# A change to a kernel

A Trainium2 kernel in Tile. Each change is traced through the code before it is run; then its result is given, and at the end why.

## The inputs

The reference program's inputs, by name, type and shape:

~~~text
x: float32 [6250, 256]
src: int32 [200000]
dst: int32 [200000]
L0_gnn_W: float32 [256, 256]
L0_gnn_b: float32 [256]
L0_mix_Wqkv: float32 [768, 256]
L0_mix_ln1_g: float32 [256]
L0_mix_ln1_b: float32 [256]
L0_mix_W1: float32 [256, 256]
L0_mix_b1: float32 [256]
L0_mix_W2: float32 [256, 256]
L0_mix_b2: float32 [256]
L0_mix_ln2_g: float32 [256]
L0_mix_ln2_b: float32 [256]
L0_ffn_gate_w: float32 [256, 8]
L0_ffn_gate_b: float32 [8]
L0_ffn_w1: float32 [8, 256, 1024]
L0_ffn_b1: float32 [8, 1024]
L0_ffn_w2: float32 [8, 1024, 256]
L0_ffn_b2: float32 [8, 256]
~~~

## The kernel

This version passes the check below. Parts that the changes do not touch are left out, as marked.

~~~python
from contextlib import ExitStack
import concourse.bass as bass
import concourse.tile as tile
from concourse import mybir
from concourse._compat import with_exitstack
F32 = mybir.dt.float32
BF16 = mybir.dt.bfloat16
I32 = mybir.dt.int32
U16 = mybir.dt.uint16
AF = mybir.ActivationFunctionType
OP = mybir.AluOpType
AX = mybir.AxisListType
PSUM = bass.MemoryType.PSUM
DRAM = bass.MemoryType.DRAM
P = 128
N_NODES = 6250
N_EDGES = 200000
D = 256
NB = 49
TAIL = N_NODES - (NB - 1) * P
NT = (N_EDGES + P - 1) // P
LAST = N_EDGES - (NT - 1) * P
NC = (NT + P - 1) // P
SE = 64
LP, LR = 125, 25
LN = 8
SN, ST = 112, 7
SW = 384
TRASH = 6400
AGR = TRASH + P
ND = (NB + 1) // 2
NDC = ND // 5
GN = 6
NG = 22
HID = NB * GN // 2
NGB = NB // 2
EB = 34
NGT = NGB * EB
NGC = (NGT + P - 1) // P
GB = 11
LAG = 8
SIDE = 0.56
NX = 6
FIRST = 1.2
ROW = 2 * D + 2
N_EXP = 8
DFF = 1024
CAP = 977
SLOTS = N_EXP * CAP
NCT = (CAP + P - 1) // P
EPS = 1e-5
FAR = 1.0e6
@with_exitstack
def graph_block_kernel(
    ctx: ExitStack,
    tc: tile.TileContext,
    x, src, dst, gnn_w, gnn_b, wqkv_t, ln1_g, ln1_b, w1_t, b1_c, w2_t, b2, ln2_g, ln2_b,
    gate_w, gate_b, fw1, fb1_c, fw2, fb2, out,
):
    nc = tc.nc
    V = nc.vector
    def rows(t):
        return P if t < NB - 1 else TAIL
    def node_rows(ap, t0, n):
        r = rows(t0)
        return ap[t0 * P:t0 * P + n * r, :].rearrange("(t p) d -> p t d", p=r)
    fours = [(t, 4) for t in range(0, NB - 1, 4)] + [(NB - 1, 1)]
    twos = [(t, 2) for t in range(0, NB - 1, 2)] + [(NB - 1, 1)]
    const = ctx.enter_context(tc.tile_pool(name="const", bufs=1))
    keep = ctx.enter_context(tc.tile_pool(name="keep", bufs=1))
    dram = ctx.enter_context(tc.tile_pool(name="dram", bufs=1, space=DRAM))
    def iota(pool, shape, name, pattern, base=0, mult=0, dtype=F32):
        o = pool.tile(shape, dtype, name=name)
        nc.gpsimd.iota(o, pattern=pattern, base=base, channel_multiplier=mult,
                       allow_small_or_imprecise_dtypes=True)
        return o
    g_dram = dram.tile([N_NODES, 3 * D], BF16, name="g_dram")
    agg = dram.tile([AGR, D], F32, name="agg")
    deg_dram = dram.tile([AGR, 1], F32, name="deg_dram")
    q_dram = dram.tile([len(twos), P, 2, 2 * P], F32, name="q_dram")
    xbuf = dram.tile([SLOTS, ROW], F32, name="xbuf")
    main = ExitStack()
    lists = main.enter_context(tc.tile_pool(name="lists", bufs=1))
    idx = lists.tile([P, NGC * P], I32, name="idx")
    rel = lists.tile([P, NGC * P], F32, name="rel")
    hiT = lists.tile([P, NDC, 2, 5 * NG], F32, name="hiT")
    loT = lists.tile([P, NDC, 2, 5 * NG], F32, name="loT")
    big = main.enter_context(tc.tile_pool(name="big", bufs=1))
    xs3 = big.tile([P, NB, 3 * D], BF16, name="xs3")
    xv = xs3.bitcast(F32)
    wpool = main.enter_context(tc.tile_pool(name="wts", bufs=1))
    mx = main.enter_context(tc.tile_pool(name="mx", bufs=1))
    mps = main.enter_context(tc.tile_pool(name="mmps", bufs=3, space=PSUM))
    early = ExitStack()
    raw = early.enter_context(tc.tile_pool(name="raw", bufs=1, side="right"))
    rwx = ExitStack()
    rw = rwx.enter_context(tc.tile_pool(name="raww", bufs=2, side="right"))
    rps = early.enter_context(tc.tile_pool(name="rawps", bufs=1, space=PSUM))
    kps = early.enter_context(tc.tile_pool(name="kvps", bufs=1, space=PSUM))
    LE = LR * SE
    dl = raw.tile([LP, LE], I32, name="dl")
    for p0, p1 in ((0, 32), (32, 64), (64, 96), (96, LP)):
        nc.sync.dma_start(dl[p0:p1], dst[p0 * LE:p1 * LE].rearrange("(p e) -> p e", e=LE))
    V.memset(xv[:, NB - 1, :], 0.0)
    def load_w(ap, o, name, pool=wpool):
        w = pool.tile([P, 2, o], F32, name=name)
        nc.sync.dma_start(w, ap.rearrange("(c p) o -> p c o", p=P))
        return w
    def load_x(t0, n):
        nc.sync.dma_start(xv[:rows(t0), t0:t0 + n, :D], node_rows(x, t0, n))
# ... lines 111 to 115 left out
    nx = raw.tile([LP, 1], I32, name="nx")
# ... lines 117 to 120 left out
    ident = const.tile([P, P], F32, name="ident")
    V.tensor_scalar(ident, jp, 0.0, None, op0=OP.is_equal)
    identb = const.tile([P, P], BF16, name="identb")
    V.tensor_copy(identb, ident)
    upto = const.tile([P, P], F32, name="upto")
    V.tensor_scalar(upto, jp, 0.0, None, op0=OP.is_ge)
    ones = const.tile([P, P], F32, name="ones")
    V.memset(ones, 1.0)
    pid = iota(const, [P, NB], "pid", [[P, NB]], mult=1)
    valid = const.tile([P, NB], F32, name="valid")
    V.tensor_scalar(valid, pid, float(N_NODES) - 0.5, None, op0=OP.is_lt)
    iota8 = iota(const, [P, N_EXP], "iota8", [[1, N_EXP]])
    iota8p = const.tile([P, N_EXP], F32, name="iota8p")
# ... lines 134 to 137 left out
    blank = raw.tile([P, nz, 2], F32, name="blank")
    V.memset(blank[:, :, 0:1], 0.0)
    V.memset(blank[:, :, 1:2].bitcast(I32), int(FAR))
    zeros = raw.tile([P, D], F32, name="zeros")
    V.memset(zeros, 0.0)
    mv = keep.tile([P, NB, 2], F32, name="mv")
    rstd = keep.tile([P, NB], F32, name="rstd")
    nmr = keep.tile([P, NB], F32, name="nmr")
    dinv = keep.tile([P, NB], F32, name="dinv")
    kvb = keep.tile([P, 2, 132], F32, name="kvb")
    base = keep.tile([P, N_EXP], F32, name="base")
    V.memset(base, 0.0)
    mstat = keep.tile([P, 6, 2], F32, name="mstat")
    V.memset(mstat, 1.0)
    def rsqrt(pool, o, v, add, name, bufs=1):
        r, w = v.shape
        def t(k):
            return pool.tile([P, w], F32, name=f"rs_{k}{name}", tag=f"rs_{k}{name}", bufs=bufs)[:r]
        h, s, y = t("h"), t("s"), t("y")
        V.tensor_scalar(h, v, add, -0.5, op0=OP.add, op1=OP.mult)
        V.tensor_scalar(y.bitcast(I32), h.bitcast(I32), -0.5, float(0x5F3759DF - 2 ** 22 - 2 ** 30),
                        op0=OP.mult, op1=OP.add)
        for k in range(3):
            V.tensor_mul(s, y, y)
            V.tensor_mul(s, s, h)
            V.scalar_tensor_tensor(o if k == 2 else y, s, 1.5, y, op0=OP.add, op1=OP.mult)
    def bank():
        return mps.tile([P, 512], F32, name="mm", tag="mm")
    def pair(tag, bufs, name):
        return mx.tile([P, 2, D], F32, name=name, tag=tag, bufs=bufs)
    def turn(s, r, n):
        tp = bank().rearrange("p (c m) -> p c m", c=2)
        for c in range(2):
            for i in range(n):
                nc.tensor.transpose(tp[:, c, i * r:(i + 1) * r], s[:r, i, c * P:(c + 1) * P], ident[:r, :r])
        return tp
    oneb = raw.tile([P, 1], BF16, name="oneb")
    V.memset(oneb, 1.0)
    nodef = iota(raw, [P, LN, ST], "nodef", [[1, LN], [LN * SN, ST]], mult=LN)
    negn = raw.tile([P, LN, ST], F32, name="negn")
# ... lines 178 to 180 left out
    p16 = raw.tile([P, 1], F32, name="p16")
# ... lines 182 to 185 left out
    grp2 = raw.tile([P, ST], F32, name="grp2")
    V.tensor_scalar(grp2, grp, 0.0, None, op0=OP.is_ge)
    V.scalar_tensor_tensor(grp, grp, 15.5, grp2, op0=OP.is_lt, op1=OP.mult)
    nxt = raw.tile([P, P], F32, name="nxt")
    V.tensor_scalar(nxt, jp, -1.0, None, op0=OP.is_equal)
    wrap = raw.tile([P, P], F32, name="wrap")
    V.tensor_scalar(wrap, jp, float(P - 1), None, op0=OP.is_equal)
    sel0 = raw.tile([P, P], F32, name="sel0")
# ... lines 194 to 197 left out
    nth = raw.tile([P, NGC], F32, name="nth")
    V.tensor_reduce(nth, past, AX.X, OP.add)
    rid = iota(raw, [P, NGC], "rid", [[P, NGC]], mult=1)
    goff = raw.tile([P, NGC], F32, name="goff")
    V.scalar_tensor_tensor(goff, nth, -float(EB), rid, op0=OP.mult, op1=OP.add)
    V.tensor_scalar(goff, goff, float(EB), float(P), op0=OP.add, op1=OP.mult)
    nfirst = raw.tile([P, NGC], F32, name="nfirst")
    V.tensor_scalar(nfirst, nth, 2.0 * P, -float(P), op0=OP.mult, op1=OP.add)
    gov = raw.tile([P, NGC], F32, name="gov")
# ... lines 207 to 209 left out
    selg = raw.tile([P, NG], F32, name="selg")
    V.tensor_scalar(selg, pg, pid[:, 0:1], None, op0=OP.is_equal)
    sel5 = raw.tile([P, 5, 5, NG], F32, name="sel5")
# ... lines 213 to 215 left out
    W = 5 * NG
    size = raw.tile([P, 1], F32, name="size")
    V.tensor_scalar(size, pid[:, 0:1], float(GN * (NG - 2)) - 0.5, -2.0, op0=OP.is_gt, op1=OP.mult)
    V.tensor_scalar(size, size, float(GN), None, op0=OP.add)
    hmask = raw.tile([P, 4, 32], F32, name="hmask")
    nc.gpsimd.iota(hmask, pattern=[[-32, 4], [0, 32]], base=0, channel_multiplier=1,
                   allow_small_or_imprecise_dtypes=True)
    hm2 = raw.tile([P, 4, 32], F32, name="hm2")
# ... lines 224 to 226 left out
    for i in range(2):
        va = raw.tile([P, 2, 129], F32, name=f"va{i}")
# ... lines 229 to 231 left out
    odd = raw.tile([P, 6], F32, name="odd")
    V.memset(odd, 0.0)
    def spread(ap, pool, name, n=D):
        w = pool.tile([P, n], F32, name=name)
        nc.sync.dma_start(w, bass.AP(tensor=ap.tensor, offset=ap.offset, ap=[[0, P], [1, n]]))
        return w
    def columns(ap, name):
        w = wpool.tile([P, 2], F32, name=name)
        nc.sync.dma_start(w, ap.rearrange("(c p) -> p c", p=P))
        return w
# ... lines 242 to 245 left out
    b1_s = wpool.tile([P, 2], F32, name="b1_s")
# ... lines 247 to 256 left out
    kv_ps = kps.tile([P, 2, 132], F32, name="kv_ps")
    cr_ps = rps.tile([P, 512], F32, name="cr_ps")
    sm_ps = rps.tile([P, 512], F32, name="sm_ps")
    one_by_one = (dst.rearrange("(n o) -> n o", o=1), src.rearrange("(n o) -> n o", o=1))
    begin = raw.tile([P, NB + 1], F32, name="begin")
    V.memset(begin[:, NB:], float(N_EDGES))
    normed_to = [0]
    def x_stats(t1):
        while normed_to[0] < t1:
            next(stats)
            yield
    def by_eights():
        for t0 in range(0, NB, 8):
            t1 = min(NB, t0 + 8)
            for t in range(t0, t1):
                r = rows(t)
                six = rw.tile([P, 6], F32, name="six", tag="six", bufs=4)
# ... lines 274 to 281 left out
    def four(name):
        t = mx.tile([P, 2 * ROW], F32, name=name, tag="slot", bufs=3)
        return t[:, :4 * D].rearrange("p (t d) -> p t d", d=D)
    def in_parts(t0, n, xs):
        r = rows(t0)
        part = [xs3[:r, t0:t0 + n, c * D:(c + 1) * D] for c in range(3)]
        nc.scalar.copy(part[0], xs[:r, :n, :])
        yield
        rest = four("rest")
        V.tensor_tensor(rest[:r, :n, :], xs[:r, :n, :], part[0], op=OP.subtract)
        yield
        nc.scalar.copy(part[1], rest[:r, :n, :])
        yield
        V.tensor_tensor(part[2], rest[:r, :n, :], part[1], op=OP.subtract)
    def row_weights():
        w = raw.tile([P, NB], F32, name="w", tag="w")
        V.tensor_mul(w, rstd, dinv)
        nb = raw.tile([P, NB], F32, name="nb", tag="nb")
        V.scalar_tensor_tensor(nb, mv[:, :, 0], -1.0, w, op0=OP.mult, op1=OP.mult)
        return w, nb
# ... lines 302 to 320 left out
    def all_of(g):
        for _ in g:
            pass
    found = {}
    def search():
        lastf = raw.tile([LP, LR], F32, name="lastf")
        V.tensor_copy(lastf, dl[:, SE - 1::SE])
        for g in range(LR):
            lt = rw.tile([LP, SN * ST], BF16, name="lt", tag="lt", bufs=2)
            V.tensor_scalar(lt, reps[:LP], lastf[:, g:g + 1], None, op0=OP.is_gt)
            for k in range(ST):
                nc.tensor.matmul(cr_ps[:SN, k:k + 1], lt[:, k * SN:(k + 1) * SN], oneb[:LP],
                                 start=(g == 0 and k == 0), stop=(g == LR - 1 and k == ST - 1))
            if g % 3 == 2:
                yield
        at0 = raw.tile([SN, ST], F32, name="at0")
        V.tensor_scalar(at0, cr_ps[:SN, :ST], float(SE), float(N_EDGES - SW), op0=OP.mult, op1=OP.min)
        at0i = raw.tile([SN, ST], I32, name="at0i")
        V.tensor_copy(at0i, at0)
        ers = []
        def window(k):
            er = rw.tile([SN, SW], I32, name="er", tag="er", bufs=4)
            nc.gpsimd.indirect_dma_start(
                out=er, out_offset=None, in_=one_by_one[0],
                in_offset=bass.IndirectOffsetOnAxis(ap=at0i[:, k:k + 1], axis=0))
            ers.append(er)
# ... lines 347 to 349 left out
        cnt = raw.tile([SN, LN, ST], F32, name="cnt")
        for k in range(0, ST, 2):
            for i in range(LN):
                jr = rw.tile([SN, SW], BF16, name="jr", tag="jr", bufs=1)
                V.tensor_scalar(jr, ers[k], nodef[:SN, i, k:k + 1], None, op0=OP.is_lt, op1=OP.add,
                                accum_out=cnt[:, i, k:k + 1])
                if k + 1 < ST:
                    ja = rw.tile([SN, SW], BF16, name="ja", tag="ja", bufs=1)
# ... lines 358 to 365 left out
        full = found["full"] = raw.tile([SN, ST], F32, name="full")
# ... lines 367 to 369 left out
        mask = raw.tile([SN, LN * ST, ST], F32, name="mask")
# ... lines 371 to 373 left out
        for i in range(LN):
            pick = rw.tile([P, P], F32, name="pick", tag="pick")
# ... lines 376 to 384 left out
        deg = raw.tile([P, NB], F32, name="deg")
# ... lines 386 to 388 left out
    def edge_lists():
        fb_ps = sm_ps[:, 64:64 + NGB]
        nc.tensor.matmul(fb_ps, sel0, begin[:, 1:2 * NGB:2], start=True, stop=True)
        fb = raw.tile([P, NGB], F32, name="fb")
        V.tensor_copy(fb, fb_ps)
        fd = raw.tile([P, NGB], F32, name="fd")
# ... lines 395 to 397 left out
        gst = raw.tile([P, NGC], F32, name="gst")
# ... lines 399 to 401 left out
        gsi = raw.tile([P, NGC], I32, name="gsi")
        V.tensor_scalar(gsi, gst, float(N_EDGES - P), None, op0=OP.min)
        picked = []
        for k, (v, w) in enumerate(((begin, NDC), (pid, NDC), (size, 1))):
# ... lines 406 to 409 left out
            t = raw.tile([P, w], F32, name=f"picked{k}")
# ... lines 411 to 413 left out
        ei = raw.tile([P, NDC], I32, name="ei")
        V.tensor_scalar(ei[:W], first[:W], float(N_EDGES - 2 * P), None, op0=OP.min)
        yield
        def gathered(c):
            return [rw.tile([P, P], I32, name=o, tag=o) for o in ("gd", "gs")]
        def fetch(tiles, r, at):
            for w, a in zip(tiles, one_by_one):
                nc.gpsimd.indirect_dma_start(out=w[:r], out_offset=None, in_=a,
                                             in_offset=bass.IndirectOffsetOnAxis(ap=at, axis=0))
        got = {}
        def ask(c):
            if c < NGC:
                got[c] = [rw.tile([P, P], I32, name=o, tag=o) for o in ("gd", "gs")]
                fetch(got[c], P, gsi[:, c:c + 1])
            elif c < NGC + NDC:
                d = c - NGC
                got[c] = [rw.tile([P, 2 * P], I32, name=o, tag=o) for o in ("wd", "ws")]
                fetch(got[c], W, ei[:W, d:d + 1])
        vend = found["vend"] = raw.tile([P, NDC], F32, name="vend")
# ... lines 433 to 437 left out
        for c in range(NGC):
            if c % 4 == 0:
                et = [rps.tile([P, 512], F32, name="et_ps", tag="et_ps", bufs=2) for _ in range(2)]
# ... lines 441 to 453 left out
        for c in range(NDC):
            wd, ws = got.pop(NGC + c)
            hs = rw.tile([P, 2 * P], I32, name="hs", tag="hs")
            kf = wd.bitcast(F32)
            V.tensor_scalar(kf[:W], wd[:W], node0[:W, c:c + 1], None, op0=OP.subtract)
            vl = rw.tile([P, 2 * P], F32, name="vl", tag="vl", bufs=1)
# ... lines 460 to 472 left out
            for v, o in ((kf, hiT), (lf, loT)):
                et_ps = rps.tile([P, 512], F32, name="et_ps", tag="et_ps", bufs=2)
# ... lines 475 to 480 left out
    def checked():
        hl = LE // 2
        for i, w in ((0, hl), (1, hl - 1)):
            sh = rw.tile([LP, hl], BF16, name="sh", tag="sh", bufs=1)
# ... lines 485 to 492 left out
        wide = raw.tile([1, NGB], F32, name="wide")
# ... lines 494 to 497 left out
    def first_chain():
# ... lines 499 to 502 left out
        live = True
        for f in fours:
            for _ in graph_rows(*f, w, nb, False):
                yield
                if live:
                    live = next(lists, "end") != "end"
        if live:
            yield from lists
        yield from checked()
    def blanks(t, n):
        r = min(P, SLOTS - t * P)
        slots = xbuf[t * P:t * P + n * r, :].rearrange("(t p) d -> p t d", p=r)
        for c in range(2):
            nc.sync.dma_start(slots[:, :, c * D:(c + 1) * D], zeros[:r].unsqueeze(1).to_broadcast([r, n, D]))
        nc.sync.dma_start(slots[:, :, 2 * D:], blank[:r, :n, :])
    def first_passes():
        NGR = len(twos)
        xts, xnts = {}, {}
        late = []
        def load(gi):
            if NX <= gi < NGR:
                t0, n = twos[gi]
                xts[gi] = pair("X", 4, "xt")
                nc.sync.dma_start(xts[gi][:rows(t0), :n, :], node_rows(x, t0, n))
        def normed(gi):
            t0, n = twos[gi]
            r = rows(t0)
            all_of(x_stats(t0 + n))
            xn = pair("S", 3, "xn")
            for i in range(n):
                v = xts[gi][:r, i, :] if gi >= NX else xv[:r, t0 + i, :D]
                nc.scalar.activation(xn[:r, i, :], v, AF.Identity,
                                     bias=nmr[:r, t0 + i:t0 + i + 1], scale=rstd[:r, t0 + i:t0 + i + 1])
            return xn
        def turned(gi, xn):
            t0, n = twos[gi]
            tp = turn(xn, rows(t0), n)
            xnts[gi] = pair("B", 4, "xnt")
            nc.scalar.copy(xnts[gi][:, :, :n * rows(t0)], tp[:, :, :n * rows(t0)])
        def outer(t, r, ek, va):
            for g in range(2):
                nc.tensor.matmul(kv_ps[:, g, :129], ek[:r, g * P:(g + 1) * P], va[:r, g, :],
                                 start=(t == 0 and g == 0), stop=(t == NB - 1 and g == 1))
        turned(0, normed(0))
        yield
        for gi in range(NGR):
# ... lines 549 to 568 left out
            for i in range(n):
# ... lines 570 to 573 left out
                ek = rw.tile([P, D], F32, name="ek", tag="ek", bufs=1)
                nc.scalar.activation(ek[:r], kp[:r, :D], AF.Exp)
                rk = rw.tile([P, D], F32, name="rk", tag="rk", bufs=1)
# ... lines 577 to 580 left out
                V.scalar_tensor_tensor(ek[:r], ek[:r], 1.0, rk[:r], op0=OP.min, op1=OP.add)
                if i == 0 and xn is not None:
                    turned(gi + 1, xn)
                late.append((t0 + i, r, ek, va))
                yield
                if i == 0 and n > 1:
                    outer(*late.pop())
            z0, z1 = (nz * k // (NGR - 1) for k in (gi, gi + 1))
# ... lines 589 to 591 left out
    with tc.manual_schedule():
        all_of(x_stats(8))
        V.tensor_add(lb_s, lb_s, b2_s)
        F, C = first_passes(), first_chain()
        f = c = 0
        live = [True, True]
        while any(live):
            if live[1]:
                live[1] = next(C, "end") != "end"
                c += 1
            while live[0] and (f < FIRST * c or not live[1]):
                live[0] = next(F, "end") != "end"
                f += 1
        for g in range(2):
# ... lines 606 to 609 left out
        bad = raw.tile([1, 1], F32, name="bad")
        V.tensor_reduce(bad, odd_ps[:1], AX.X, OP.add)
        badi = raw.tile([1, 1], I32, name="badi")
# ... lines 613 to 615 left out
    with tc.If(flag == 1):
        with tc.tile_pool(name="gp", bufs=1, side="right") as gp:
            def gbank(name, w=P):
                return rps.tile([P, 512], F32, name=name, tag="et_ps", bufs=2)[:, :w]
            di = gp.tile([P, NC, P], I32, name="di")
            si = gp.tile([P, NC, P], I32, name="si")
            nc.gpsimd.iota(di[:, NC - 1, :], pattern=[[1, P]], base=TRASH, channel_multiplier=0)
            V.memset(si[:, NC - 1, :], 0)
            for d, ap in ((di, dst), (si, src)):
                end = (NC - 1) * P * P
                nc.sync.dma_start(d[:, :NC - 1, :], ap[:end].rearrange("(c p e) -> p c e", p=P, e=P))
                w = (N_EDGES - end) // P
                nc.sync.dma_start(d[:w, NC - 1, :], ap[end:end + w * P].rearrange("(p e) -> p e", e=P))
                nc.sync.dma_start(d[w:w + 1, NC - 1, :LAST], ap[end + w * P:].rearrange("(p e) -> p e", p=1))
            nc.sync.dma_start(agg[N_NODES:N_NODES + 2 * P, :].rearrange("(t p) d -> p t d", p=P),
                              zeros.unsqueeze(1).to_broadcast([P, 2, D]))
            nc.sync.dma_start(agg[N_NODES + 2 * P:AGR, :], zeros[:AGR - N_NODES - 2 * P, :])
            trash = gp.tile([P, 1], F32, name="trash")
            V.tensor_scalar(trash, pid[:, 0:1], float(TRASH), None, op0=OP.add)
            dc = gp.tile([P, P], F32, name="dc")
            sc = gp.tile([P, P], I32, name="sc")
            def turned(c):
                for s, o in ((di, dc), (si, sc)):
                    cf = gp.tile([P, P], F32, name="cf", tag="dg")
                    V.tensor_copy(cf, s[:, c, :])
                    ct_ps = gbank("ct_ps")
                    nc.tensor.transpose(ct_ps, cf, ident)
                    V.tensor_copy(o, ct_ps)
            def merged(i):
                cur = gp.tile([P, 1], F32, name="cur", tag="cur")
                V.tensor_copy(cur, dc[:, bass.ds(i, 1)])
                dg = gp.tile([P, P], F32, name="dg", tag="dg")
# ... lines 648 to 650 left out
                eq = gp.tile([P, P], F32, name="eq", tag="eq")
                V.tensor_scalar(eq, rp_, cur, None, op0=OP.is_equal)
                fore = gp.tile([P, P], F32, name="fore", tag="fore")
                V.scalar_tensor_tensor(fore, jp, 0.0, eq, op0=OP.is_lt, op1=OP.mult)
                rep = gp.tile([P, 1], F32, name="rep", tag="rep")
                V.tensor_reduce(rep, fore, AX.X, OP.add)
                V.tensor_scalar(rep, rep, 0.0, None, op0=OP.is_equal)
                to = gp.tile([P, 1], F32, name="to", tag="to")
                V.tensor_scalar(to, cur, trash, rep, op0=OP.subtract, op1=OP.mult)
                V.tensor_scalar(to, to, trash, None, op0=OP.add)
                toi = gp.tile([P, 1], I32, name="toi", tag="toi")
# ... lines 662 to 664 left out
            for c in range(NC):
                turned(c)
                with tc.For_i(0, P, 1) as i:
                    eq, toi = merged(i)
                    ct = gp.tile([P, 1], F32, name="ct", tag="ct")
# ... lines 670 to 673 left out
            dg2 = gp.tile([P, AGR // P], F32, name="dg2")
# ... lines 675 to 679 left out
            for c in range(NC):
                turned(c)
                with tc.For_i(0, P, 1) as i:
                    eq, toi = merged(i)
                    gi = gp.tile([P, 1], I32, name="gi", tag="gi")
                    V.tensor_copy(gi, sc[:, bass.ds(i, 1)])
                    g3 = gp.tile([P, 3 * D], BF16, name="g3", tag="g3")
# ... lines 687 to 689 left out
                    eb = gp.tile([P, P], BF16, name="eb", tag="eb")
# ... lines 691 to 694 left out
                    sm = gp.tile([P, D], F32, name="smg", tag="smg")
# ... lines 696 to 707 left out
    with tc.tile_pool(name="ga", bufs=GB, side="right") as ga, \
            tc.tile_pool(name="de", bufs=2, side="right") as de, \
            tc.tile_pool(name="gaps", bufs=2, space=PSUM) as gps, \
            tc.tile_pool(name="deps", bufs=1, space=PSUM) as dps, \
            tc.tile_pool(name="bups", bufs=2, space=PSUM) as bps, \
            tc.manual_schedule():
        sums = {}
        there = set()
        scatters = []
        def put_sum(t, ps):
            gi = t // 2
            if gi not in sums:
                sums[gi] = pair("G", 3, "ag")
            nc.scalar.copy(sums[gi][:, t % 2, :], ps)
            there.add(t)
        def onehots(u, p):
            c, b = divmod(u, 5)
            o = []
            for g in (2 * p, 2 * p + 1):
                for h in range(2):
                    col = b * NG + g
                    lo = de.tile([P, P], BF16, name="lo", tag="lo", bufs=8)
                    V.tensor_scalar(lo, rowb, loT[:, c, h, col:col + 1], None, op0=OP.is_equal)
                    hi = de.tile([P, NB * GN], BF16, name="hi", tag="hi", bufs=8)
                    V.tensor_scalar(hi, hib, hiT[:, c, h, col:col + 1], None, op0=OP.is_equal)
                    o.append((lo, hi))
            return o
        def dense():
# ... lines 736 to 738 left out
            for u in range(ND + 1):
                for p in range(half):
                    if u >= 1 and p >= 1:
                        A = mats[u - 1]
                        if p == 1:
                            acc_ps = dps.tile([P, D], F32, name="ps_d", tag="ps_d")
                        for hi in range((p - 1) * NB // (half - 1), p * NB // (half - 1)):
                            for h in range(3):
                                nc.tensor.matmul(acc_ps, A[:, hi, :], xs3[:, hi, h * D:(h + 1) * D],
                                                 start=(hi == 0 and h == 0), stop=(hi == NB - 1 and h == 2))
                    coming = None
                    if u < ND:
                        if p == 0:
                            mats[u] = de.tile([P, NB, P], BF16, name="A", tag="A")
                        coming = (u, p, onehots(u, p))
                    if made is not None:
                        uu, pp, oh = made
                        for i in range(2):
                            g = 2 * pp + i
                            w = GN if g < NG - 2 else 4
                            at = GN * g if g < NG - 1 else P - 4
                            bp = bps.tile([P, 512], F32, name="bp", tag="bp")
                            for h in range(2):
                                lo, hi = oh[2 * i + h]
                                nc.tensor.matmul(bp[:, :NB * GN], lo, hi, start=(h == 0), stop=(h == 1))
                            nc.scalar.copy(mats[uu][:, :, at:at + w],
                                           bp[:, :NB * GN].rearrange("p (s k) -> p s k", k=GN)[:, :, :w])
                        if pp == half - 1:
                            V.tensor_tensor(mats[uu][:, 2 * uu, :], mats[uu][:, 2 * uu, :], identb, op=OP.add)
                    made = coming
                    if u >= 1 and p == half - 1:
                        put_sum(2 * (u - 1), acc_ps)
                    yield
        def gather():
            tiles = {}
            ps = None
            for j in range(NGT + LAG):
                if j < NGT:
                    gt = ga.tile([P, 3 * D], BF16, name="gt", tag="gt")
                    nc.gpsimd.indirect_dma_start(
                        out=gt, out_offset=None, in_=g_dram,
                        in_offset=bass.IndirectOffsetOnAxis(ap=idx[:, j:j + 1], axis=0))
                    oh = ga.tile([P, P], BF16, name="oh", tag="oh")
                    V.tensor_scalar(oh, rowb, rel[:, j:j + 1], None, op0=OP.is_equal)
                    tiles[j] = (gt, oh)
                i = j - LAG
                if i >= 0:
                    k, e = divmod(i, EB)
                    t = 2 * k + 1
                    if e == 0:
                        ps = gps.tile([P, D], F32, name="ps", tag="ps")
                        for h in range(3):
                            nc.tensor.matmul(ps, identb, xs3[:, t, h * D:(h + 1) * D], start=(h == 0), stop=False)
                    gt, oh = tiles.pop(i)
                    for h in range(3):
                        nc.tensor.matmul(ps, oh, gt[:, h * D:(h + 1) * D], start=False,
                                         stop=(e == EB - 1 and h == 2))
                    if e == EB - 1:
                        put_sum(t, ps)
                yield
        def small(shape, name, bufs=2, dtype=F32):
            return mx.tile(shape, dtype, name=name, tag=name, bufs=bufs)
        def routing(batch, lgt, slots):
            tiles = [(gi, i) for gi in batch for i in range(twos[gi][1])]
            m = len(tiles)
            t0 = twos[batch[0]][0]
            fullm = [P, m, N_EXP]
            def per_token(ap):
                return ap.unsqueeze(2).to_broadcast(fullm)
            def a3(name):
                return small([P, 4, N_EXP], name)[:, :m, :]
            def a2(name):
                return small([P, 4], name)[:, :m]
            lg = lgt[:, :m, :]
            red = a2("red")
            V.tensor_reduce(red, lg, AX.X, OP.max)
            pr = a3("pr")
            V.tensor_tensor(pr, lg, per_token(red), op=OP.subtract)
            nc.scalar.activation(pr, pr, AF.Exp)
            yield
            V.tensor_reduce(red, pr, AX.X, OP.add)
            V.reciprocal(red, red)
            V.tensor_tensor(pr, pr, per_token(red), op=OP.mult)
            top = a2("top")
            V.tensor_reduce(top, pr, AX.X, OP.max)
            V.tensor_tensor(pr, pr, per_token(top), op=OP.is_equal)
            V.scalar_tensor_tensor(pr, pr, -float(N_EXP), iota8p.unsqueeze(1).to_broadcast(fullm),
                                   op0=OP.mult, op1=OP.add)
            ei = a2("ei")
            V.tensor_reduce(ei, pr, AX.X, OP.min)
            oh = a3("ohr")
            V.tensor_tensor(oh, iota8.unsqueeze(1).to_broadcast(fullm), per_token(ei), op=OP.is_equal)
            V.tensor_tensor(oh, oh, per_token(valid[:, t0:t0 + m]), op=OP.mult)
            fore = small([P, 5, N_EXP], "fore")
            V.memset(fore[:, 0, :], 0.0)
            for b in range(m):
                V.tensor_add(fore[:, b + 1, :], fore[:, b, :], oh[:, b, :])
            yield
            pp = bank()
            nc.tensor.matmul(pp[:, :(m + 1) * N_EXP], ones, fore[:, :m + 1, :].rearrange("p t e -> p (t e)"),
                             start=True, stop=False)
            nc.tensor.matmul(pp[:, :m * N_EXP], upto, oh.rearrange("p t e -> p (t e)"), start=False, stop=True)
            yield
            run = a3("run")
            V.tensor_tensor(run, pp[:, :m * N_EXP].rearrange("p (t e) -> p t e", e=N_EXP),
                            base.unsqueeze(1).to_broadcast(fullm), op=OP.add)
            V.tensor_tensor(base, base, pp[:, m * N_EXP:(m + 1) * N_EXP], op=OP.add)
            V.tensor_mul(run, run, oh)
            pos = a2("pos")
            V.tensor_reduce(pos, run, AX.X, OP.add)
            kept = a2("kept")
            V.tensor_scalar(kept, pos, float(CAP), None, op0=OP.is_le)
            b = 0
            for gi in batch:
                n = twos[gi][1]
                V.tensor_tensor(slots[gi][:, :n, 2 * D], top[:, b:b + n], kept[:, b:b + n], op=OP.mult)
                b += n
            V.tensor_scalar(ei, ei, float(CAP), FAR - 1.0, op0=OP.mult, op1=OP.add)
            V.tensor_add(pos, pos, ei)
            put = small([P, 4], "put", dtype=I32)
            V.scalar_tensor_tensor(put[:, :m], kept, -FAR, pos, op0=OP.mult, op1=OP.add)
            for b, (gi, i) in enumerate(tiles):
                r = rows(twos[gi][0])
                ins = nc.gpsimd.indirect_dma_start(
                    out=xbuf, out_offset=bass.IndirectOffsetOnAxis(ap=put[:r, b:b + 1], axis=0),
                    in_=slots[gi][:r, i, :], in_offset=None, bounds_check=SLOTS - 1, oob_is_err=False)
                tc.declare_no_dep(ins.ins, group="tokens", reason="each token has a slot of its own")
                tc.add_to_no_dep_group("tokens", ins.ins)
                yield
        def rounds():
            NGR = len(twos)
            xts, qs, ss, slots = {}, {}, {}, {}
            lgt = None
            def load(gi):
                if gi < NGR:
                    t0, n = twos[gi]
                    r = rows(t0)
                    xts[gi] = pair("X", 4, "xt")
                    nc.sync.dma_start(xts[gi][:r, :n, :], node_rows(x, t0, n))
                    qs[gi] = pair("Q", 2, "q")
                    nc.sync.dma_start(qs[gi][:, :, :n * r], q_dram[gi, :, :, :n * r])
            def of(gi):
                t0, n = twos[gi]
                return t0, n, rows(t0)
            def stats(s, r, n, at):
                for i in range(n):
                    six = small([P, 6], "six")
                    V.bn_stats(six[:r], s[:r, i, :])
                    V.bn_aggr(mstat[:r, at + i, :], six[:r])
            load(0)
            yield
            for k in range(-2, NGR):
                a = k + 2 if k + 2 < NGR else None
                b = k + 1 if 0 <= k + 1 < NGR else None
                c = k if k >= 0 else None
                while c is not None and any(twos[c][0] + i not in there for i in range(twos[c][1])):
                    yield
                if a is not None:
                    load(a + 1)
                    at0, an, ar = of(a)
                    s = ss[a] = pair("S", 3, "s")
                    for i in range(an):
                        nc.scalar.activation(s[:ar, i, :], xts[a][:ar, i, :], AF.Identity,
                                             bias=nmr[:ar, at0 + i:at0 + i + 1], scale=rstd[:ar, at0 + i:at0 + i + 1])
                if c is not None:
                    ct0, cn, cr = of(c)
                    ag = sums.pop(c)
                    tp = turn(ag, cr, cn)
                    agt = pair("B", 4, "agt")
                    nc.scalar.copy(agt[:, :, :cn * cr], tp[:, :, :cn * cr])
                yield
                def attend(i):
                    q = qs[a]
                    ap_ = bank()[:, :264].rearrange("p (g w) -> p g w", g=2)
                    for g in range(2):
                        nc.tensor.matmul(ap_[:ar, g, :], q[:, g, i * ar:(i + 1) * ar], kvb[:, g, :],
                                         start=True, stop=True)
                    return ap_
                def attended(i, ap_):
                    z = small([P, 2, 4], "z")
                    V.tensor_scalar(z[:ar], ap_[:ar, :, 128:132], 1e-6, None, op0=OP.add)
                    V.reciprocal(z[:ar], z[:ar])
                    u = small([P, D], "u", bufs=1)
                    V.tensor_tensor(
                        u[:ar].rearrange("p (g h m) -> p g h m", g=2, h=4),
                        ap_[:ar, :, 0:128].rearrange("p g (h m) -> p g h m", h=4),
                        z[:ar].unsqueeze(3).to_broadcast([ar, 2, 4, 32]), op=OP.mult)
                    V.tensor_add(ss[a][:ar, i, :], ss[a][:ar, i, :], u[:ar])
                if a is not None:
                    ap0 = attend(0)
                yield
                if c is not None:
                    hp = bank().rearrange("p (c m) -> p c m", c=2)
                    for i in range(cn):
                        for h in range(2):
                            nc.tensor.matmul(hp[:cr, i, :], agt[:, h, i * cr:i * cr + cr], gnn_w_s[:, h, :],
                                             start=(h == 0), stop=(h == 1))
                if a is not None:
                    attended(0, ap0)
                    if an > 1:
                        ap1 = attend(1)
                yield
                if a is not None and an > 1:
                    attended(1, ap1)
                if c is not None:
                    slot = slots[c] = mx.tile([P, 2, ROW], F32, name="slot", tag="slot", bufs=3)
                    V.tensor_copy(slot[:, :cn, 2 * D + 1].bitcast(I32), pid[:, ct0:ct0 + cn])
                    for i in range(cn):
                        V.scalar_tensor_tensor(ag[:cr, i, :], hp[:cr, i, :], dinv[:cr, ct0 + i:ct0 + i + 1],
                                               gnn_b_s[:cr], op0=OP.mult, op1=OP.add)
                yield
                if a is not None:
                    stats(ss[a], ar, an, 0)
                yield
                if c is not None:
                    V.scalar_tensor_tensor(slot[:cr, :cn, D:2 * D], ag[:cr, :cn, :], 0.0, xts.pop(c)[:cr, :cn, :],
                                           op0=OP.max, op1=OP.add)
                    nc.sync.dma_start(node_rows(out, ct0, cn), slot[:cr, :cn, D:2 * D])
                    stats(slot[:, :, D:2 * D], cr, cn, 4)
                yield
                rs = small([P, 6], "rs")
                nb = small([P, 6], "nb")
                rsqrt(mx, rs, mstat[:, :, 1], EPS, "r", bufs=1)
                V.scalar_tensor_tensor(nb, mstat[:, :, 0], -1.0, rs, op0=OP.mult, op1=OP.mult)
                yield
                def norm(o, s, r, n, at):
                    for i in range(n):
                        nc.scalar.activation(o[:r, i, :], s[:r, i, :], AF.Identity, bias=nb[:r, at + i:at + i + 1],
                                             scale=rs[:r, at + i:at + i + 1])
                if a is not None:
                    norm(ss[a], ss[a], ar, an, 0)
                if c is not None:
                    norm(slot[:, :, :D], slot[:, :, D:2 * D], cr, cn, 4)
                yield
                if a is not None:
                    nn = an * ar
                    tp = turn(ss[a], ar, an)
                    x1t = pair("B", 4, "x1t")
                    for h in range(2):
                        nc.scalar.activation(x1t[:, h, :nn], tp[:, h, :nn], AF.Identity, bias=be1_c[:, h:h + 1],
                                             scale=g1_c[:, h:h + 1])
                    V.tensor_mul(s[:ar, :an, :], s[:ar, :an, :],
                                 ln1_g_s[:ar].unsqueeze(1).to_broadcast([ar, an, D]))
                if b is not None:
                    bt0, bn, br = of(b)
                    norm(ss[b], ss[b], br, bn, 2)
                yield
                if c is not None:
                    tp = turn(slot[:, :, :D], cr, cn)
                    xmt = pair("B", 4, "xmt")
                    nc.scalar.copy(xmt[:, :, :cn * cr], tp[:, :, :cn * cr])
                if a is not None:
                    V.tensor_add(s[:ar, :an, :], s[:ar, :an, :], lb_s[:ar].unsqueeze(1).to_broadcast([ar, an, D]))
                yield
                if a is not None:
                    hp = bank().rearrange("p (c m) -> p c m", c=2)
                    for g in range(2):
                        for h in range(2):
                            nc.tensor.matmul(hp[:, g, :nn], w1_s[:, h, g * P:(g + 1) * P], x1t[:, h, :nn],
                                             start=(h == 0), stop=(h == 1))
                    ht = pair("B", 4, "ht")
                    for g in range(2):
                        nc.scalar.activation(ht[:, g, :nn], hp[:, g, :nn], AF.Gelu, bias=b1_s[:, g:g + 1])
                if b is not None:
                    V.tensor_mul(ss[b][:br, :bn, :], ss[b][:br, :bn, :],
                                 ln2_g_s[:br].unsqueeze(1).to_broadcast([br, bn, D]))
                yield
                if c is not None:
                    lp = bank()
                    for i in range(cn):
                        for h in range(2):
                            nc.tensor.matmul(lp[:cr, i * N_EXP:(i + 1) * N_EXP], xmt[:, h, i * cr:i * cr + cr],
                                             gate_s[:, h, :], start=(h == 0), stop=(h == 1))
                    if lgt is None:
                        lgt, batch = small([P, 4, N_EXP], "lgt"), []
                        if cr < P:
                            V.memset(lgt, 0.0)
                    at = 2 * len(batch)
                    batch.append(c)
                if b is not None:
                    V.tensor_add(xts[b][:br, :bn, :], xts[b][:br, :bn, :],
                                 ln2_b_s[:br].unsqueeze(1).to_broadcast([br, bn, D]))
                    V.tensor_add(xts[b][:br, :bn, :], xts[b][:br, :bn, :], ss.pop(b)[:br, :bn, :])
                yield
                if c is not None:
                    V.tensor_tensor(lgt[:cr, at:at + cn, :], lp[:cr, :cn * N_EXP].rearrange("p (t e) -> p t e", e=N_EXP),
                                    gate_b_s[:cr].unsqueeze(1).to_broadcast([cr, cn, N_EXP]), op=OP.add)
                if a is not None:
                    yp = bank().rearrange("p (c m) -> p c m", c=2)
                    for i in range(an):
                        for g in range(2):
                            nc.tensor.matmul(yp[:ar, i, :], ht[:, g, i * ar:i * ar + ar], w2_s[:, g, :],
                                             start=(g == 0), stop=(g == 1))
                yield
                if a is not None:
                    V.tensor_add(s[:ar, :an, :], yp[:ar, :an, :], s[:ar, :an, :])
                    stats(s, ar, an, 2)
                yield
                if c is not None and (len(batch) == 2 or c == NGR - 1):
                    yield from routing(batch, lgt, slots)
                    lgt = None
        G, Dn, S = gather(), dense(), rounds()
        n_dense = (ND + 1) * (NG // 2)
        done_d = done_s = 0
        alive = {"g": True, "d": True, "s": True}
        def step(name, gen):
            if alive[name]:
                try:
                    next(gen)
                except StopIteration:
                    alive[name] = False
        j = 0
        while any(alive.values()):
            step("g", G)
            while alive["d"] and done_d * (NGT + LAG) < n_dense * (j + 1):
                step("d", Dn)
                done_d += 1
            while alive["s"] and done_s < SIDE * (j + 1):
                step("s", S)
                done_s += 1
            j += 1
    main.close()
    with tc.tile_pool(name="fw", bufs=2) as fw, tc.tile_pool(name="fc", bufs=1) as fc, \
            tc.tile_pool(name="fps", bufs=2, space=PSUM) as fps:
        fb1_s = fc.tile([P, N_EXP * 8], F32, name="fb1_s")
        nc.scalar.dma_start(fb1_s, fb1_c)
        fb2_s = fc.tile([P, N_EXP, D], F32, name="fb2_s")
        nc.scalar.dma_start(fb2_s.rearrange("p e d -> p (e d)"),
                            bass.AP(tensor=fb2.tensor, offset=fb2.offset, ap=[[0, P], [1, N_EXP * D]]))
        last = CAP - (NCT - 1) * P
        for e in range(N_EXP):
            w1e = fw.tile([P, 2, DFF], F32, name="w1e", tag="w1e")
            nc.sync.dma_start(w1e, fw1[e].rearrange("(c p) f -> p c f", p=P))
            w2e = fw.tile([P, DFF // P, D], F32, name="w2e", tag="w2e")
            nc.sync.dma_start(w2e, fw2[e].rearrange("(c p) d -> p c d", p=P))
            xe = fw.tile([P, NCT, ROW], F32, name="xe", tag="xe")
            r0 = e * CAP
            for i0, i1 in ((0, 4), (4, NCT - 1)):
                nc.sync.dma_start(xe[:, i0:i1, :],
                                  xbuf[r0 + i0 * P:r0 + i1 * P, :].rearrange("(t p) d -> p t d", p=P))
            nc.sync.dma_start(xe[:last, NCT - 1, :], xbuf[r0 + (NCT - 1) * P:r0 + CAP, :])
            who = fw.tile([P, NCT], I32, name="who", tag="who")
            for i0, i1, r in ((0, 4, P), (4, NCT - 1, P), (NCT - 1, NCT, last)):
                V.tensor_copy(who[:r, i0:i1], xe[:r, i0:i1, 2 * D + 1].bitcast(I32))
            for i0 in range(0, NCT, 4):
                tiles = [(i, P if i < NCT - 1 else last) for i in range(i0, i0 + 4)]
                nn = sum(r for _, r in tiles)
                xet = fw.tile([P, 2, 512], F32, name="xet", tag="xet")
                for c in range(2):
                    tp = fps.tile([P, 512], F32, name="tpf", tag="tpf")
                    for i, r in tiles:
                        nc.tensor.transpose(tp[:, (i - i0) * P:(i - i0) * P + r],
                                            xe[:r, i, c * P:(c + 1) * P], ident[:r, :r])
                    nc.scalar.copy(xet[:, c, :nn], tp[:, :nn])
                hm = fw.tile([P, DFF // P, 512], F32, name="hm", tag="hm")
                for f in range(DFF // P):
                    hp = fps.tile([P, 512], F32, name="hpf", tag="hpf", bufs=3)
                    for c in range(2):
                        nc.tensor.matmul(hp[:, :nn], w1e[:, c, f * P:(f + 1) * P], xet[:, c, :nn],
                                         start=(c == 0), stop=(c == 1))
                    nc.scalar.activation(hm[:, f, :nn], hp[:, :nn], AF.Relu,
                                         bias=fb1_s[:, e * 8 + f:e * 8 + f + 1])
                for j in range(0, 4, 2):
                    pair = tiles[j:j + 2]
                    y = fw.tile([P, 2, D], F32, name="y", tag="y")
                    for k, (i, r) in enumerate(pair):
                        yp = fps.tile([P, D], F32, name="ypf", tag="ypf")
                        for f in range(DFF // P):
                            nc.tensor.matmul(yp[:r, :], hm[:, f, (i - i0) * P:(i - i0) * P + r], w2e[:, f, :],
                                             start=(f == 0), stop=(f == DFF // P - 1))
                        V.tensor_add(y[:r, k, :], yp[:r, :], fb2_s[:r, e, :])
                        nc.scalar.activation(y[:r, k, :], y[:r, k, :], AF.Copy, scale=xe[:r, i, 2 * D:2 * D + 1])
                    parts = [(slice(0, 2), P)] if pair[1][1] == P else [(slice(0, 1), P), (slice(1, 2), last)]
                    fin = fw.tile([P, 2, D], I32, name="fin", tag="fin")
                    rep = fw.tile([P, 2, D], F32, name="rep", tag="rep")
                    neg = fw.tile([P, 2, D], F32, name="neg", tag="neg")
                    for k, r in parts:
                        V.tensor_scalar(fin[:r, k], y[:r, k], 0.0, 0.0, op0=OP.mult, op1=OP.is_equal)
                        V.tensor_scalar(rep[:r, k], y[:r, k], 0.0, 1.0e4, op0=OP.is_gt, op1=OP.mult)
                        V.tensor_scalar(neg[:r, k], y[:r, k], 0.0, -1.0e4, op0=OP.is_lt, op1=OP.mult)
                        V.tensor_add(rep[:r, k], rep[:r, k], neg[:r, k])
                        V.copy_predicated(rep[:r, k], fin[:r, k], y[:r, k])
                        i = pair[0][0] + k.start
                        V.tensor_add(rep[:r, k], rep[:r, k], xe[:r, i:i + k.stop - k.start, D:2 * D])
                    for k, (i, r) in enumerate(pair):
                        ins = nc.gpsimd.indirect_dma_start(
                            out=out, out_offset=bass.IndirectOffsetOnAxis(ap=who[:r, i:i + 1], axis=0),
# ... lines 1126 to 1128 left out
_INS = ["x", "src", "dst", "gnn_w", "gnn_b", "wqkv_t", "ln1_g", "ln1_b", "w1_t", "b1_c", "w2_t", "b2",
        "ln2_g", "ln2_b", "gate_w", "gate_b", "fw1", "fb1_c", "fw2", "fb2"]
def kernel(**inputs):
# ... lines 1132 to 1135 left out
    def given(name):
        return _np.asarray(inputs[name])
# ... lines 1138 to 1151 left out
    for name in _INS:
        a = _np.ascontiguousarray(arrays[name])
        sent[f"in_{name}"] = a
        args.append(nc.dram_tensor(f"in_{name}", a.shape, mybir.dt.from_np(a.dtype), kind="ExternalInput").ap())
    args.append(nc.dram_tensor("out_0", (N_NODES, D), F32, kind="ExternalOutput").ap())
# ... lines 1157 to 1161 left out
~~~

## The check

Each version is built for the chip and then run in the instruction-level simulator with its race detector on. The run must end, and the outputs must be finite and agree with the reference within bounds. A version can fail by a data race, a semaphore race, a deadlock, NaN or inf, wrong values, a read of memory that it has not written, or a refusal by the build. The simulator fills memory that was never written with NaN and refuses most reads of bytes that still belong to an earlier tile. Tile gives a tile its slot at its first write; tiles of one tag take their slots in the order in which the code first writes them, while other ready work may be reordered; a deadlock over slots is found when the kernel is built. The race detector takes semaphore waits and drains, with what follows from them, as order. Queue order serves between TensorE's matmuls and transposes, except in the row-tile case below; on another engine it does not order a compute instruction's write after an earlier compute instruction's read, whatever the distance. It also counts as data races, when nothing orders them, two engines on one PSUM bank and 32-partition quadrant, reads included; two matmuls from different row tiles of one tiling mode into one bank and quadrant; and two Pool instructions in which different Q7 cores both read or both write the same 16 partitions, the cores being counted from each operand's start partition. A wait on an engine's compute instruction covers its earlier compute instructions. Most reads of SBUF or PSUM bytes last written under another tensor's name are refused, padding included.

## Change 1, to the kernel above

~~~diff
--- before.py
+++ after.py
@@ -39,7 +39,7 @@
 NGC = (NGT + P - 1) // P
 GB = 11
 LAG = 8
-SIDE = 0.56
+SIDE = 0.74
 NX = 6
 FIRST = 1.2
 ROW = 2 * D + 2
@@ -814,7 +814,9 @@
             V.tensor_reduce(red, lg, AX.X, OP.max)
             pr = a3("pr")
             V.tensor_tensor(pr, lg, per_token(red), op=OP.subtract)
+            yield
             nc.scalar.activation(pr, pr, AF.Exp)
+            yield
             yield
             V.tensor_reduce(red, pr, AX.X, OP.add)
             V.reciprocal(red, red)
@@ -833,6 +835,7 @@
             V.memset(fore[:, 0, :], 0.0)
             for b in range(m):
                 V.tensor_add(fore[:, b + 1, :], fore[:, b, :], oh[:, b, :])
+            yield
             yield
             pp = bank()
             nc.tensor.matmul(pp[:, :(m + 1) * N_EXP], ones, fore[:, :m + 1, :].rearrange("p t e -> p (t e)"),
@@ -893,6 +896,7 @@
                 c = k if k >= 0 else None
                 while c is not None and any(twos[c][0] + i not in there for i in range(twos[c][1])):
                     yield
+                yield
                 if a is not None:
                     load(a + 1)
                     at0, an, ar = of(a)
@@ -961,6 +965,7 @@
                 rsqrt(mx, rs, mstat[:, :, 1], EPS, "r", bufs=1)
                 V.scalar_tensor_tensor(nb, mstat[:, :, 0], -1.0, rs, op0=OP.mult, op1=OP.mult)
                 yield
+                yield
                 def norm(o, s, r, n, at):
                     for i in range(n):
                         nc.scalar.activation(o[:r, i, :], s[:r, i, :], AF.Identity, bias=nb[:r, at + i:at + i + 1],
@@ -969,6 +974,7 @@
                     norm(ss[a], ss[a], ar, an, 0)
                 if c is not None:
                     norm(slot[:, :, :D], slot[:, :, D:2 * D], cr, cn, 4)
+                yield
                 yield
                 if a is not None:
                     nn = an * ar
@@ -1055,6 +1061,7 @@
                 done_d += 1
             while alive["s"] and done_s < SIDE * (j + 1):
                 step("s", S)
+                if not alive['s'] and not sums.get('pr'): print('S end',j,done_s); sums['pr']=1
                 done_s += 1
             j += 1
     main.close()
~~~

### Trace

1. Hunks in order.
   - `SIDE` goes from 0.56 to 0.74: the number of `rounds()` steps issued per `j`.
   - `routing`: a `yield` before the Exp on `pr`, and a second one after it.
   - `routing`: a second `yield` between `fore` and `pp = bank()`.
   - `rounds`: a `yield` after the wait on `there`, before `load(a + 1)` and before `sums.pop(c)`.
   - `rounds`: a `yield` between `rs`/`nb` and `norm`.
   - `rounds`: a `yield` after `norm`, before `turn(ss[a], ...)`.
   - Driver: a `print` guarded by `sums.get('pr')`, then `sums['pr']=1`.
   No shape, index, operand or pool size changes.

2. What can move? A bare `yield` emits nothing, so the order of instructions inside `rounds()` plus `routing()` is unchanged. Only its interleaving with `gather()` and `dense()` shifts. Tags `X`, `Q`, `S`, `B`, `slot`, `mm` and the `small` tags are touched only by `rounds()` in this phase. `gt`, `oh` and `ps` belong to gather; `A`, `lo`, `hi`, `ps_d` and `bp` to dense. Rotation inside each of those tags is therefore the same sequence as before. The one tag that crosses generators is `G`, bufs=3, written in `put_sum` and read by `rounds()`.

3. Can the fourth `G` tile be written before the readers of the first have been issued, which under `tc.manual_schedule()` would be a slot deadlock? First the producers. NGT = 24*34 = 816, so gather has 824 steps. `put_sum(2k+1)` falls at i = 34k+33, that is j+1 = 34k+42. Dense has 26*11 = 286 steps. `put_sum(2(u-1))` is in step 11u+11, reached when j+1 > 2.881*(11u+10). With g = u-1 that is about 31.69g+60.5.
   - g=0: allocated at 42, complete at about 61.
   - g=3: allocated at 144.
   - g=12: dense 441, gather 450.
   - g=21: dense 726, gather 756.
   - g=24: only t=48, at about 821.

4. Now the consumer. A full round had 14 yields and now has 17. Routing had 3+4 = 7 and now has 6+4 = 10 (one before Exp, one more after it, one more after `fore`), once per two rounds. Mean: 17.5 before, 22 now. Supply per 34-j period is 19.04 before and 25.16 now. In the early stretch, where dense sets the 31.69-j period, it is 23.45 now. Demand of 22 stays below supply, and the load ratio drops from 0.92 to 0.87, so no backlog accumulates.

5. First trips: `load(0)` costs one step and k=-2 and k=-1 cost 17 each, 35 steps in all, issued by j+1 of about 48. Then c=0 waits until about 61. The last read of `ag` is `V.scalar_tensor_tensor(slot[:cr, :cn, D:2 * D], ag[...` in the segment after the sixth yield of the round. About 7 steps, or 10 units of j, give 71, well before g=3 at 144.

6. Middle: k=19 carries routing, 27 steps = 37 j, from 688 to 725. c=20 is complete at 722, starts near 725, and reads `ag` by about 735. Its `G` slot is wanted by g=23 at about 789. Last: c=21 is complete at 756, read by about 767, and g=24 wants the slot at about 821. The margin is at least 50 j throughout, so the slot question closes on these numbers.

7. Does the faster pace let `rounds()` read an unfinished sum? The loop `while c is not None and any(... not in there ...)` still precedes the new `yield`, and `there` only grows. `sums.pop(c)` comes after both `put_sum` calls have issued the ACT copies, and Tile orders the transposes behind them.

8. Do locals survive the new yields? `rs`, `nb`, `pr`, `fore`, `s` and `slot` are generator locals, and no one else allocates their tags in this phase. `base` and `mstat` are written in this phase only by this generator. Exp on `pr` still follows the subtract, and the sum still follows Exp.

9. Bank conflicts: the `mm`, `ps`, `ps_d` and `bp` pools total 3+2+1+2 = 8 banks, and live tiles never share one. Token scatters interleave differently with the gathers on Pool. They write `xbuf` while gathers read `g_dram`, disjoint tensors; the no-dep group holds only scatters to distinct slots.

10. The driver line: `sums['pr']=1` adds a string key after S has ended. `put_sum` tests integer `gi`, and only `rounds()` pops, so nothing collides; the print emits no instruction. The loop ends: gather and dense stop near j=824, and S needs about 35+25*22 = 585 steps plus waits against 610 supplied by then, and `while any(alive.values())` drains the rest.

11. Weighing: the riskiest access is the ACT copy into `sums[gi]` that reuses a `G` slot. It is closed by `sums.pop(c)` and the last `ag` read falling about 50 or more j before the reuse. No unseen part of `dense` changes its printed yield count. The forecast is that the version passes.

Verdict before the run: it passes the check (chance of passing: 93 in 100).

### Result

The version passed the check.

## Why change 1 passed

A near version deadlocked:

~~~text
DeadlockException: Deadlock detected!
Tile ag_17978 (needed by I-17979, InstTensorCopy from kernel.py::721) is waiting for a slot of tag 'G' of pool 'mx' (bufs=3); all of that tag's slots are held by ag_15512, ag_16344, ag_17178.
Tile gt_18153 (needed by I-18156, InstDMACopy from kernel.py::778) is waiting for a slot of tag 'gt' (without tag= or offset=, a tile's tag is its name) of pool 'ga' (bufs=11); all of that tag's slots are held by gt_17861, gt_17873, gt_17921, gt_17930, gt_17994, gt_18003, gt_18015, gt_18050, gt_18073, gt_18082, gt_18138.
If the tiles on a line above must be live at the same time, raise bufs= for their tag or give some of them another tag.
[cut]
~~~

From that version to this one:

~~~diff
--- before.py
+++ after.py
@@ -40,5 +40,5 @@
 GB = 11
 LAG = 8
-SIDE = 0.56
+SIDE = 0.74
 NX = 6
 FIRST = 1.2
~~~

The change adds bare `yield`s to `rounds()` and `routing()`. They emit nothing, but each uses one of the turns counted by `done_s < SIDE * (j + 1)`. The weak point is tag `G` in `put_sum`: `pair("G", 3, "ag")` needs the slot of the sum three pairs earlier, whose last reader, the `V.scalar_tensor_tensor(slot[...], ag[...], ...)`, must already be issued.

Two rounds with one routing now take 34 + 10 = 44 turns, so 22 each. Gather delivers a sum every 34 j. `SIDE = 0.74` supplies 25.16 turns in that time, and 23.45 in dense's 31.69 j, so the readers keep up.

At 0.56 the supply is 19.04. A round then takes about 39.3 j and the lag grows until, by this count, the `G` reuse overtakes the reader around the eleventh pair. The near version's message shows it: `ag_17978` waits while three `ag` tiles hold all of tag `G`. The `gt` line with its eleven holders is likely the same jam seen from gather. The two versions differ only in `SIDE`. That the schedule cannot reorder past the wait is inferred from `tc.manual_schedule()` and the message.

On a chip. No chip run of this version is shown, and a pass in the simulator leaves that open.

The trace in hindsight. Steps 3 to 6 decided it, by setting the turns per round against the pace of the sums and the three `G` slots. Recounted: 14 to 17 yields per round, 7 to 10 per full routing, 22 mean against 25.16 and 23.45; first reuse at 144 against a read near 71, later ones at about 789 against 735 and 821 against 767. The total is 35 + 425 + 127 = 587 turns, which fits "about 585", below 610. Dense's pace in steps 3 and 11 rests on `half`, set in left-out lines; the printed `n_dense` implies 11. The pass settles the `G` slot doubt of step 3, and it settles the bank and scatter doubts of step 9 for the checker only.

To carry over. When a change adds `yield`s to one of several generators interleaved by a fixed ratio under a manual schedule, recount its turns per item against the turns the ratio grants, and compare the last reader's turn with the turn at which the shared tag's slot is reused, late in the loop as well as early.
